# Hybrid transformer layer with linear attention, routed experts and softmax attention

A Trainium2 kernel in raw Bass, and a series of changes to it. Each change is traced through the code, then its result is given.

The kernel runs a linear attention stage, two expert stages and a softmax attention stage on 16 tiles of 128 tokens, held in `X`, `H` and `work`. Each stage runs in one or more `nc.Block()` sections with one instruction queue per engine, and semaphores order the queues. In the softmax stage, `project` normalises `X`, projects queries and keys, splits each into three bf16 parts in `parts`, and stores them to `q_parts` and `k_parts` in DRAM. The sync engine loads them back into `qst` and `kst`, one group of four heads at a time. `attend` then fills `probs` through `ACT.Exp` and normalises the weighted values into `ctxb`.

## The inputs

The reference program's inputs, by name, type and shape:

~~~text
L0_attn_a_x: float32 [2, 1024, 128]
L0_attn_a_Wq: float32 [128, 128]
L0_attn_a_Wk: float32 [128, 128]
L0_attn_a_Wv: float32 [128, 128]
L0_attn_a_Wo: float32 [128, 128]
L0_attn_a_bo: float32 [128]
L0_attn_b_Wq: float32 [128, 128]
L0_attn_b_bq: float32 [128]
L0_attn_b_Wk: float32 [128, 128]
L0_attn_b_bk: float32 [128]
L0_attn_b_Wv: float32 [128, 128]
L0_attn_b_bv: float32 [128]
L0_attn_b_Wo: float32 [128, 128]
L0_attn_b_bo: float32 [128]
L0_attn_b_gamma: float32 [128]
L0_attn_b_beta: float32 [128]
L0_ffn_router_w: float32 [128, 8]
L0_ffn_router_b: float32 [8]
L0_ffn_w1: float32 [8, 128, 1024]
L0_ffn_w2: float32 [8, 512, 128]
~~~

## The kernel

This version passes the check below. Parts that the changes do not touch are left out, as marked.

~~~python
from contextlib import ExitStack
import concourse.bass as bass
from concourse import mybir
F32 = mybir.dt.float32
BF16 = mybir.dt.bfloat16
I32 = mybir.dt.int32
ACT = mybir.ActivationFunctionType
ALU = mybir.AluOpType
AX_X = mybir.AxisListType.X
P = 128
BATCH, SEQ = 2, 1024
NT = BATCH * SEQ // P
CH = SEQ // P
LN_EPS = 1e-5
EXPERTS, FFN = 8, 512
FJ = FFN // P
BLOCKS = NT + EXPERTS - 1
HEADS, DK = 16, 8
HG = 4
QH = 512
PARTS = 3
PRODUCTS = [(a, b) for a in range(PARTS) for b in range(PARTS - a)]
PROWS = len(PRODUCTS) * DK
SHIFT_ROW = 2 * PROWS
ROWS = SHIFT_ROW + PARTS
SCALE = (1.0 / DK) ** 0.5
HGROUPS = HEADS // HG
UNITS = BATCH * SEQ // QH
KT = SEQ // P
QT = QH // P
def constants():
# ... lines 32 to 34 left out
    rows = [
        np.eye(P),
        (p[:, None] < p[None, :]),
        np.tile(EXPERTS - e, (P, 1)),
        np.tile(P * np.arange(NT), (P, 1)),
        np.tile((e[None, :] <= e[:, None]).reshape(1, -1), (P, 1)),
        np.tile(np.arange(BLOCKS), (P, 1)),
    ]
    return np.ascontiguousarray(np.concatenate(rows, axis=1).astype(np.float32))
CONST_COLS = 2 * P + EXPERTS + NT + EXPERTS * EXPERTS + BLOCKS
def hybrid_layer(nc, x, a_wq, a_wk, a_wv, a_wo, a_bo, b_wq, b_bq, b_wk, b_bk, b_wv, b_bv, b_wo, b_bo,
                 b_gamma, b_beta, router_w, router_b, w1, w2, consts, out):
    with ExitStack() as ctx:
        def sb(name, shape, dt=F32):
            return ctx.enter_context(nc.sbuf_tensor(name, shape, dt))
        scope = [ctx]
        used = []
        def sem(name):
            used.append(scope[-1].enter_context(nc.semaphore(name)))
            return used[-1]
        def own(stack):
            return lambda name, shape, dt=F32: stack.enter_context(nc.sbuf_tensor(name, shape, dt))
        def dram(name, shape, dt):
            return nc.dram_tensor(name, shape, dt, kind="Internal").ap()
        psum = ctx.enter_context(nc.psum_tensor("psum", [P, 8, 512], F32))
        banks = [psum[:, n, :] for n in range(8)]
        X = sb("X", [P, NT, P])
        H = sb("H", [P, NT, P])
        work = sb("work", [P, NT, P])
        tab = sb("tab", [P, CONST_COLS])
        ident = tab[:, 0:P]
        before = tab[:, P:2 * P]
        at = 2 * P
# ... lines 68 to 86 left out
        brow = sb("brow", [P, 4, P])
        stats = sb("stats", [P, NT, 6])
        mean = sb("mean", [P, NT])
        var = sb("var", [P, NT])
# ... lines 91 to 94 left out
        w1_in, w2_in, bw_in = sem("w1_in"), sem("w2_in"), sem("bw_in")
        pad_in = sem("pad_in")
        scattered = sem("scattered")
        gathered = [sem(f"gathered{g}") for g in range(4)]
        slots_dram = dram("slots", [BLOCKS * P, P], F32)
        ys_dram = dram("ys", [BLOCKS * P, P], F32)
        qd = dram("q_parts", [len(PRODUCTS), BATCH * P, SEQ], BF16)
        kd = dram("k_parts", [len(PRODUCTS), BATCH * P, SEQ], BF16)
        def tile_of(t, i):
            return t[:, bass.ds(i, 1), :].rearrange("p a b -> p (a b)")
        def linker(eng, done):
            count = [0]
            def link(ins):
                count[0] += 1
                ins.then_inc(done, 1)
                eng.wait_ge(done, count[0])
            return link
        def norm_stats(dve, link, src, stats_done, var_ready, std_ready):
            for t in range(NT):
                dve.bn_stats(stats[:, t, :], src[:, t, :]).then_inc(stats_done, 1)
            dve.wait_ge(stats_done, NT)
            link(dve.tensor_tensor(mean[:], stats[:, :, 1], stats[:, :, 4], ALU.add))
            link(dve.tensor_scalar(mean[:], mean[:], 0.5, None, ALU.mult))
            link(dve.tensor_tensor(ln_a[:], stats[:, :, 1], stats[:, :, 4], ALU.subtract))
            link(dve.scalar_tensor_tensor(ln_a[:], ln_a[:], 0.25, ln_a[:], ALU.mult, ALU.mult))
            link(dve.tensor_tensor(ln_b[:], stats[:, :, 2], stats[:, :, 5], ALU.add))
            link(dve.scalar_tensor_tensor(var[:], ln_b[:], 1.0 / P, ln_a[:], ALU.mult, ALU.add))
            dve.tensor_scalar(var[:], var[:], LN_EPS, None, ALU.add).then_inc(var_ready, 1)
            dve.wait_ge(std_ready, 1)
            link(dve.reciprocal(rstd[:], ln_a[:]))
            link(dve.tensor_tensor(ln_b[:], rstd[:], rstd[:], ALU.mult))
            link(dve.tensor_tensor(ln_b[:], ln_b[:], var[:], ALU.mult))
            link(dve.tensor_scalar(ln_b[:], ln_b[:], -0.5, 1.5, ALU.mult, ALU.add))
            link(dve.tensor_tensor(rstd[:], rstd[:], ln_b[:], ALU.mult))
        def norm_sqrt(act, var_ready, std_ready):
            act.wait_ge(var_ready, 1)
            act.activation(ln_a[:], var[:], ACT.Sqrt).then_inc(std_ready, 1)
        def normed(dve, dst, src, t):
            return dve.tensor_scalar(dst, src, mean[:, t:t + 1], rstd[:, t:t + 1], ALU.subtract, ALU.mult)
        def linear_attention(sb):
            VX = P + 1
# ... lines 136 to 154 left out
            wT_done, wT_copied, wp_done, wp_copied = (sem(f"a_{n}") for n in ("wT", "wTc", "wp", "wpc"))
            link_d, stats_done, var_ready, std_ready = (sem(f"a_{n}") for n in ("link", "stats", "var", "std"))
            hn_ready, t_done, hT_ready, g_done, v_done = (sem(f"a_{n}") for n in ("hn", "t", "hT", "g", "v"))
            gT_ready, vx_ready, s_done, sT_ready, sTm_ready = (sem(f"a_{n}") for n in ("gT", "vx", "s", "sT", "sTm"))
            bd_done, o_done, o_stored, state_ready, ones_ready = (
                sem(f"a_{n}") for n in ("bd", "o", "os", "state", "ones"))
            fin, zero_ready = sem("a_fin"), sem("a_zero")
            with nc.Block() as block:
                @block.sync
                def _(sp):
                    xt = x.rearrange("b (t p) c -> p (b t) c", p=P)
                    sp.dma_start(X[:], xt).then_inc(x_in, 16)
                    sp.dma_start(tab[:], consts).then_inc(const_in, 16)
                    for n, w in enumerate((a_wq, a_wk, a_wv, a_wo)):
                        sp.dma_start(aw[:, n, :], w).then_inc(aw_in, 16)
                    sp.dma_start(abo_sb[:], a_bo.partition_broadcast(P)).then_inc(aw_in, 16)
                    sp.dma_start(rw_sb[:], router_w).then_inc(bw_in, 16)
                    sp.dma_start(rb_sb[:], router_b.partition_broadcast(P)).then_inc(bw_in, 16)
                    for n, w in enumerate((b_wq, b_wk, b_wv, b_wo)):
                        sp.dma_start(bw_sb[:, n, :], w).then_inc(bw_in, 16)
                    for n, v in enumerate((b_bq, b_bk)):
                        sp.dma_start(bcol[:, n:n + 1], v.rearrange("(c o) -> c o", o=1)).then_inc(bw_in, 16)
                    for n, v in enumerate((b_bv, b_bo, b_gamma, b_beta)):
                        sp.dma_start(brow[:, n, :], v.partition_broadcast(P)).then_inc(bw_in, 16)
                    sp.wait_ge(zero_ready, 1)
                    sp.dma_start(slots_dram.rearrange("(n p) c -> p n c", p=P),
                                 zero_pad[:].unsqueeze(1).broadcast_to([P, BLOCKS, P])).then_inc(pad_in, 16)
                    sp.dma_start(w1_sb[:], w1.rearrange("e c n -> c e n")).then_inc(w1_in, 16)
                    sp.dma_start(w2_sb[:], w2.rearrange("e (j p) c -> p e j c", p=P)).then_inc(w2_in, 16)
                @block.gpsimd
                def _(pool):
                    pool.memset(zero_pad[:], 0.0).then_inc(zero_ready, 1)
                    pool.memset(neg_ones[:], -1.0)
                    pool.memset(ones_bf[:], 1.0)
                    pool.memset(vx[:], 1.0).then_inc(ones_ready, 1)
                    pool.wait_ge(x_in, 16)
                    pool.wait_ge(cast_done, 4)
                    with pool.Fori(0, CH) as i:
                        for b in range(BATCH):
                            n = i * 2 + b + 1
                            pool.wait_ge(sT_ready, n)
                            pool.tensor_tensor(sTm[:, b, :], sT[:, b, :], keep_less_1[:], ALU.add
                                               ).then_inc(sTm_ready, 1)
                @block.vector
                def _(dve):
                    link = linker(dve, link_d)
                    dve.wait_ge(const_in, 16)
                    dve.tensor_copy(ident_bf[:], ident).then_inc(cast_done, 1)
                    dve.tensor_copy(before_bf[:], before).then_inc(cast_done, 1)
                    link(dve.tensor_tensor(keep[:], before, ident, ALU.add))
# ... lines 205 to 208 left out
                    norm_stats(dve, link, X, stats_done, var_ready, std_ready)
                    dve.wait_ge(ones_ready, 1)
                    with dve.Fori(0, CH) as i:
                        for b in range(BATCH):
# ... lines 213 to 251 left out
                def _(act):
                    act.wait_ge(wT_done, 1)
                    act.activation(woT[:], banks[0][:, 0:P], ACT.Copy).then_inc(wT_copied, 1)
                    act.wait_ge(wp_done, 1)
                    act.activation(gmat[:], banks[1][:, 0:P], ACT.Copy, scale=0.01).then_inc(wp_copied, 1)
                    act.activation(vmat[:], banks[1][:, P:2 * P], ACT.Copy).then_inc(wp_copied, 1)
                    norm_sqrt(act, var_ready, std_ready)
                    with act.Fori(0, CH) as i:
                        for b in range(BATCH):
                            act.wait_ge(t_done, i * 2 + b + 1)
                            act.activation(hT[:, b, :], banks[4 * b][:, 0:P], ACT.Copy).then_inc(hT_ready, 1)
                        for b in range(BATCH):
                            act.wait_ge(g_done, i * 2 + b + 1)
                            act.activation(gT[:, b, :], banks[4 * b + 1][:, 0:P], ACT.Copy).then_inc(gT_ready, 1)
                @block.tensor
                def _(pe):
                    pe.wait_ge(const_in, 16)
                    pe.wait_ge(aw_in, 16 * 5)
                    pe.transpose(banks[0][:, 0:P], aw[:, 3, :], ident).then_inc(wT_done, 1)
                    pe.matmul(banks[1][:, 0:P], aw[:, 0, :], aw[:, 1, :], start=True, stop=True)
                    pe.wait_ge(wT_copied, 1)
                    pe.matmul(banks[1][:, P:2 * P], aw[:, 2, :], woT[:], start=True, stop=True
                              ).then_inc(wp_done, 1)
                    pe.wait_ge(wp_copied, 2)
                    pe.wait_ge(ones_ready, 1)
                    with pe.Fori(0, CH) as i:
                        for b in range(BATCH):
                            pe.wait_ge(hn_ready, i * 2 + b + 1)
                            pe.transpose(banks[4 * b][:, 0:P], hn[:, b, :], ident).then_inc(t_done, 1)
                        for b in range(BATCH):
                            n = i * 2 + b + 1
# ... lines 283 to 305 left out
        def experts(layer, own_sb):
            tag = f"f{layer}"
            def sb(name, shape, dt=F32):
                return own_sb(f"{tag}_{name}", shape, dt)
# ... lines 310 to 346 left out
            def inside(n, lo=0):
                return not isinstance(n, int) or lo <= n < BLOCKS
            with nc.Block() as block:
                @block.vector
                def _(dve):
# ... lines 352 to 391 left out
                    dve.tensor_copy(slot_i[:], slot_f[:]).then_inc(slots_ready, 1)
                    def step(n, s, stored):
                        if inside(n + 1):
                            dve.wait_ge(xt_done, n + 2)
                            dve.tensor_copy(xT[:, 1 - s, :], banks[5][:, 0:P]).then_inc(xT_ready, 1)
                        if inside(n):
# ... lines 398 to 400 left out
                        if inside(n - 2):
                            dve.wait_ge(y_done, n - 1)
                            if inside(n - 2, 2):
                                dve.wait_ge(y_out[s], (stored - 1) * 16)
                            dve.tensor_copy(yout[:, s, :], banks[6][:, 0:P]).then_inc(y_ready, 1)
                    dve.wait_ge(xt_done, 1)
                    dve.tensor_copy(xT[:, 0, :], banks[5][:, 0:P]).then_inc(xT_ready, 1)
                    steps(dve, step)
# ... lines 409 to 414 left out
                def _(act):
                    norm_sqrt(act, var_ready, std_ready)
                    for g in range(NT // 4):
                        act.wait_ge(t_done, g + 1)
                        act.activation(hT_g[:, g % 2, :], banks[g % 2][:], ACT.Copy).then_inc(t_copied, 1)
                    act.wait_ge(e_in, 1)
                    act.activation(rt_a[:], rt_a[:], ACT.Exp).then_inc(e_done, 1)
                    def step(n, s, stored):
                        if inside(n):
                            act.wait_ge(up_done, n + 1)
                            act.activation(up[:, s, :], banks[2 * s][:], ACT.Silu).then_inc(up_ready, 1)
                        if inside(n - 1):
                            act.wait_ge(gt_done, n)
                            act.activation(gatedT[:, 1 - s, :], banks[4][:], ACT.Copy).then_inc(gT_ready, 1)
                    steps(act, step)
                @block.tensor
                def _(pe):
# ... lines 432 to 440 left out
                    for g in range(NT // 4):
                        pe.wait_ge(h_ready, 4 * g + 4)
                        for k in range(4):
                            last = pe.transpose(banks[g % 2][:, k * P:(k + 1) * P], H[:, 4 * g + k, :], ident)
                        last.then_inc(t_done, 1)
                        if g:
                            logits(g - 1)
                    logits(NT // 4 - 1)
                    pe.wait_ge(oh_ready, 1)
                    ohf = onehot_bf[:].rearrange("p t e -> p (t e)")
                    pe.matmul(banks[4][:, 0:NT * EXPERTS], ones_bf[:], ohf, start=True, stop=True)
                    pe.matmul(banks[3][:, 0:NT * EXPERTS], before_bf[:], ohf, start=True, stop=False)
                    for t in range(NT - 1):
                        last = pe.matmul(banks[3][:, (t + 1) * EXPERTS:NT * EXPERTS], ones_bf[:],
                                         onehot_bf[:, t:t + 1, :].broadcast_to([P, NT - 1 - t, EXPERTS]),
                                         start=False, stop=(t == NT - 2))
                    last.then_inc(r_done, 1)
                    pe.wait_ge(w1_in, 16)
                    pe.wait_ge(w2_in, 16)
                    def expert_of(n):
                        return pe.value_load(owner[0:1, bass.ds(n, 1)], min_val=0, max_val=EXPERTS - 1)
                    def enter(s, use):
                        pe.wait_ge(xin_ready[s], use * 16)
                        pe.transpose(banks[5][:, 0:P], xin[:, s, :], ident).then_inc(xt_done, 1)
                    def step(n, s, stored):
                        if inside(n):
                            e = expert_of(n)
                            pe.wait_ge(xT_ready, n + 1)
                            for half in range(2):
                                last = pe.matmul(banks[2 * s + half][:], xT[:, s, :],
                                                 w1_sb[:, bass.ds(e, 1), half * FFN:(half + 1) * FFN]
                                                 .rearrange("p a n -> p (a n)"), start=True, stop=True)
                            last.then_inc(up_done, 1)
                        if inside(n + 1):
                            enter(1 - s, stored + 1 + s)
                        if inside(n - 1):
                            pe.wait_ge(gated_ready, n)
                            if inside(n - 1, 1):
                                pe.wait_ge(gT_ready, n - 1)
                            for j in range(FJ):
                                last = pe.transpose(banks[4][:, j * P:(j + 1) * P],
                                                    gated[:, 1 - s, j * P:(j + 1) * P], ident)
                            last.then_inc(gt_done, 1)
                        if inside(n - 2):
                            e = expert_of(n - 2)
                            pe.wait_ge(gT_ready, n - 1)
                            if inside(n - 2, 1):
                                pe.wait_ge(y_ready, n - 2)
                            for j in range(FJ):
                                last = pe.matmul(banks[6][:, 0:P], gatedT[:, s, j * P:(j + 1) * P],
                                                 w2_sb[:, bass.ds(e, 1), j, :].rearrange("p a n -> p (a n)"),
                                                 start=(j == 0), stop=(j == FJ - 1))
                            last.then_inc(y_done, 1)
                    enter(0, 1)
                    steps(pe, step)
                @block.gpsimd
                def _(pool):
                    pool.wait_ge(pad_in, 16)
                    pool.wait_ge(slots_ready, 1)
                    pool.wait_ge(h_ready, NT)
                    for t in range(NT):
                        pool.indirect_dma_start(slots_dram, bass.IndirectOffsetOnAxis(slot_i[:, t:t + 1], 0),
                                                H[:, t, :], None).then_inc(scattered, 16)
                    pool.wait_ge(y_out[0], 16 * (BLOCKS - BLOCKS // 2))
                    pool.wait_ge(y_out[1], 16 * (BLOCKS // 2))
                    for t in range(NT):
                        pool.indirect_dma_start(work[:, t, :], None, ys_dram,
                                                bass.IndirectOffsetOnAxis(slot_i[:, t:t + 1], 0)
                                                ).then_inc(gathered[t // 4], 16)
                @block.sync
                def _(sp):
                    sp.wait_ge(scattered, 16 * NT * (layer + 1))
                    for s in range(2):
                        sp.dma_start(xin[:, s, :], slots_dram[s * P:(s + 1) * P, :]).then_inc(xin_ready[s], 16)
                    def step(n, s, stored):
                        if inside(n + 2):
                            sp.wait_ge(xt_done, n + 1)
                            sp.dma_start(xin[:, s, :], slots_dram[bass.ds((n + 2) * P, P), :]
                                         ).then_inc(xin_ready[s], 16)
                        if inside(n - 2):
                            sp.wait_ge(y_ready, n - 1)
                            sp.dma_start(ys_dram[bass.ds((n - 2) * P, P), :], yout[:, s, :]).then_inc(y_out[s], 16)
                    steps(sp, step)
        def softmax_attention(stack):
            sb = own(stack)
            ctxb = sb("ctxb", [P, NT, P])
            vall = sb("vall", [P, BATCH, KT, P])
            hT_g = sb("b_hT", [P, 2, 4 * P])
            qst = sb("qst", [P, UNITS, HG, QH], BF16)
            kst = sb("kst", [P, BATCH, 2, SEQ], BF16)
            parts = sb("parts", [P, 2, 2, PARTS, QH], BF16)
            q_in = [sem(f"q_in{s}") for s in range(UNITS)]
            k_in = [sem(f"k_in{b}") for b in range(BATCH)]
            qsrc = qd.rearrange("m (g pair r d) t -> m g pair r d t", pair=2, r=2, d=DK)
            ksrc = kd.rearrange("m (g pair r d) t -> m g pair r d t", pair=2, r=2, d=DK)
            LOADS = 4
            parts_out = [[sem(f"b_out{o}{s}") for s in range(2)] for o in range(2)]
            def stored(sp, b):
                for o in range(2):
                    for s in range(2):
                        sp.wait_ge(parts_out[o][s], 16 * PARTS * (b + 1))
            def load_q(sp, i, s):
                b, t0 = s // 2, s % 2 * QH
                for pair in range(2):
                    for r in range(2):
                        sp.dma_start(qst[PROWS * r:PROWS * (r + 1), s, 2 * pair + r, :],
                                     qsrc[:, bass.ds(i + b * HGROUPS, 1), pair, r, :, t0:t0 + QH]
                                     .rearrange("m g d t -> m (g d) t")).then_inc(q_in[s], 16)
            def load_k(sp, i, b):
                for pair in range(2):
                    for r in range(2):
                        sp.dma_start(kst[PROWS * r:PROWS * (r + 1), b, pair, :],
                                     ksrc[:, bass.ds(i + b * HGROUPS, 1), pair, r, :, :]
                                     .rearrange("m g d t -> m (g d) t")).then_inc(k_in[b], 16)
            def project(sb):
                full = sb("full", [P, 2, 2, QH])
                rest = sb("rest", [P, 2, 2, QH])
                link_d, stats_done, var_ready, std_ready, h_ready = (
                    sem(f"b_{n}") for n in ("link", "stats", "var", "std", "h"))
                t_done, t_copied, qk_done, v_done, head_ready, rest_ready, mid_ready, low_ready, v_ready = (
                    sem(f"b_{n}") for n in ("t", "tc", "qk", "v", "hd", "rs", "md", "lw", "vr"))
                ones_ready = sem("b_ones")
                NG = NT // 4
                with nc.Block() as block:
                    @block.gpsimd
                    def _(pool):
                        pool.memset(kst[SHIFT_ROW:P], 1.0).then_inc(ones_ready, 1)
                        pool.wait_ge(ones_ready, 1)
                        for s in range(UNITS):
                            pool.memset(qst[:, s], 0.0).then_inc(ones_ready, 1)
                    @block.vector
                    def _(dve):
                        link = linker(dve, link_d)
                        norm_stats(dve, link, X, stats_done, var_ready, std_ready)
                        for t in range(NT):
                            normed(dve, H[:, t, :], X[:, t, :], t).then_inc(h_ready, 1)
                        def split(n):
                            g, o = n // 2, n % 2
                            dve.wait_ge(head_ready, n + 1)
                            dve.tensor_tensor(rest[:, o, g % 2, :], full[:, o, g % 2, :],
                                              parts[:, o, g % 2, 0, :], ALU.subtract).then_inc(rest_ready, 1)
                        def low(n):
                            g, o = n // 2, n % 2
                            dve.wait_ge(mid_ready, n + 1)
                            dve.tensor_tensor(parts[:, o, g % 2, 2, :], rest[:, o, g % 2, :],
                                              parts[:, o, g % 2, 1, :], ALU.subtract).then_inc(low_ready, 1)
                        for n in range(2 * NG):
                            g = n // 2
# ... lines 589 to 599 left out
                    def _(act):
# ... lines 601 to 604 left out
                        def head(n):
                            g, o = n // 2, n % 2
                            act.wait_ge(qk_done, n + 1)
                            if g >= 2:
                                act.wait_ge(parts_out[o][g % 2], 16 * PARTS * (g // 2))
                                act.wait_ge(low_ready, n - 3)
                            src = banks[2 + o + 3 * (g % 2)]
                            act.activation(full[:, o, g % 2, :], src, ACT.Identity, bias=bcol[:, o:o + 1])
                            act.activation(parts[:, o, g % 2, 0, :], src, ACT.Identity,
                                           bias=bcol[:, o:o + 1]).then_inc(head_ready, 1)
                        def middle(n):
                            g, o = n // 2, n % 2
                            act.wait_ge(rest_ready, n + 1)
                            act.activation(parts[:, o, g % 2, 1, :], rest[:, o, g % 2, :], ACT.Copy
                                           ).then_inc(mid_ready, 1)
                        turned(0)
# ... lines 621 to 628 left out
                    def _(pe):
                        def turn(g):
                            pe.wait_ge(h_ready, 4 * g + 4)
                            for k in range(4):
                                last = pe.transpose(banks[g % 2][:, k * P:(k + 1) * P], H[:, 4 * g + k, :], ident)
                            last.then_inc(t_done, 1)
                        turn(0)
                        for g in range(NG):
                            if g + 1 < NG:
                                turn(g + 1)
                            pe.wait_ge(t_copied, g + 1)
                            base = 2 + 3 * (g % 2)
                            for o in range(2):
                                if g >= 2:
                                    pe.wait_ge(head_ready, 2 * (g - 2) + o + 1)
                                pe.matmul(banks[base + o], bw_sb[:, o, :], hT_g[:, g % 2, :], start=True, stop=True
                                          ).then_inc(qk_done, 1)
                            if g >= 2:
                                pe.wait_ge(v_ready, g - 1)
                            for k in range(4):
                                last = pe.matmul(banks[base + 2][:, k * P:(k + 1) * P],
                                                 hT_g[:, g % 2, k * P:(k + 1) * P], bw_sb[:, 2, :],
                                                 start=True, stop=True)
                            last.then_inc(v_done, 1)
                    @block.sync
                    def _(sp):
                        def store(n):
                            g, o = n // 2, n % 2
                            sp.wait_ge(low_ready, n + 1)
                            b, t0 = g // 2, g % 2 * QH
                            m = 0
                            for part in range(PARTS):
                                times = PARTS - part
                                dst = (qd, kd)[o][m:m + times, b * P:(b + 1) * P, t0:t0 + QH]
                                src = (parts[:, o, g % 2, part:part + 1, :].broadcast_to([P, times, QH]) if o == 0
                                       else parts[:, o, g % 2, 0:times, :])
                                sp.dma_start(dst.rearrange("m c t -> c m t"), src).then_inc(parts_out[o][g % 2], 16)
                                m += times
                        for n in range(NG):
                            store(n)
                        sp.wait_ge(ones_ready, 1 + UNITS)
                        stored(sp, 0)
                        load_k(sp, 0, 0)
                        load_q(sp, 0, 0)
                        load_q(sp, 0, 1)
                        for n in range(NG, 2 * NG):
                            store(n)
            def attend(sb):
                vst = sb("vst", [P, BATCH, KT, HG, 32])
                probs = sb("probs", [P, 4, HG, QH])
                shift = sb("shift", [P, 2, QT, HG])
                shift_rest = sb("shift_rest", [P, QT, HG])
                once = sb("once", [P, QT, HG])
                shift_parts = sb("shift_parts", [P, QT, HG, PARTS], BF16)
                shift_rows = sb("shift_rows", [HG * PARTS, 2, QH], BF16)
                ctxT = sb("ctxT", [P, QH])
                rden = sb("b_rden", [P, 2, QT, HG])
                shift_in = [sem(f"shift_in{s}") for s in range(UNITS)]
                v_staged = [sem(f"v_staged{b}") for b in range(BATCH)]
                act_filled, act_drained, dve_filled, dve_drained, values_done = (
                    sem(f"at_{n}") for n in ("af", "ad", "df", "dd", "values"))
                shift_link, parts_ready = sem("sh_link"), sem("sh_parts")
                ctxT_ready, rden_ready, v_clear = (sem(f"cx_{n}") for n in ("T", "rden", "vclear"))
                ACT_RING, DVE_RING, VALUE_BANK = 3, 2, banks[7]
                MAX_TILES = QT * HG
                PER_STEP = MAX_TILES // KT
                PER_UNIT = KT * HG + 1
                def schedule(first, last):
                    for s in range(UNITS):
                        for kt in range(KT):
                            ahead = s + 1 if kt < KT // 2 else s + 2
                            tile = (kt + KT // 2) % KT * PER_STEP
                            for j in range(HG):
                                yield "score", s, kt, j
                                if kt == 1 and j == 1 and (s or not first):
                                    yield "context", s - 1, 0, 0
                                if j % 2 == 0 and not (last and ahead >= UNITS):
                                    yield "max", ahead, tile + j // 2, 0
                            if kt:
# ... lines 708 to 710 left out
                            if kt == 2 and (s or not first):
                                yield "turn", s - 1, 0, 0
                            if kt == 5 and not (last and s == UNITS - 1):
                                yield "rows", s + 1, 0, 0
                opening = [("max", 0, n, 0) for n in range(MAX_TILES)]
                opening += [("rows", 0, 0, 0)] + [("max", 1, n, 0) for n in range(MAX_TILES // 2)]
                closing = [("values", UNITS - 1, KT - 1, 0), ("context", UNITS - 1, 0, 0), ("turn", UNITS - 1, 0, 0)]
                def numbered(work, to_act, to_dve):
                    out, scored = [], {}
# ... lines 720 to 735 left out
                GROUP_ACT, GROUP_DVE = act_end - to_act, dve_end - to_dve
# ... lines 737 to 740 left out
                def in_group(work, i, repeat=1):
                    for kind, s, a, j, place in work:
# ... lines 743 to 745 left out
                        place = repeat * size + (place - size) if ring == DVE_RING else place + (repeat - 1) * size
                        yield kind, i + s // UNITS, s % UNITS, i * UNITS + s, a, j, place, bank
                def rounds(eng, step):
                    for w in in_group(opening, 0):
                        step(*w)
                    for w in in_group(first_group, 0):
                        step(*w)
                    with eng.Fori(1, HGROUPS - 1) as i:
                        for w in in_group(middle_group, i, i):
                            step(*w)
# ... lines 756 to 761 left out
                with nc.Block() as block:
                    @block.sync
                    def _(sp):
                        def load_shift(count, s):
                            sp.wait_ge(act_drained, count)
                            for j in range(HG):
                                sp.dma_start(qst[SHIFT_ROW:ROWS, s, j, :],
                                             shift_rows[j * PARTS:(j + 1) * PARTS, s % 2, :]
                                             ).then_inc(shift_in[s], 16)
                        def group(i, last):
                            for s in range(UNITS):
                                u = i * UNITS + s
                                if not (last and s == UNITS - 1):
                                    load_shift(1 + u * PER_UNIT + 6 * HG + 1, (s + 1) % UNITS)
                                if not last:
                                    sp.wait_ge(values_done, u * KT + KT)
                                    if s % 2:
                                        load_k(sp, i + 1, s // 2)
                                    load_q(sp, i + 1, s)
                        stored(sp, 1)
                        load_k(sp, 0, 1)
                        load_q(sp, 0, 2)
                        load_q(sp, 0, 3)
                        load_shift(1, 0)
                        with sp.Fori(0, HGROUPS - 1) as i:
                            group(i, False)
                        group(HGROUPS - 1, True)
                    @block.gpsimd
                    def _(pool):
                        pool.memset(once[:], 1.0).then_inc(v_clear, 1)
                        pool.memset(vst[:], 0.0).then_inc(v_clear, 1)
                        pool.wait_ge(v_clear, 2)
                        pool.memset(vst[:, :, :, :, DK:DK + 1], 1.0).then_inc(v_clear, 1)
                        def stage(i, b):
                            pool.tensor_copy(vst[:, b, :, :, 0:DK],
                                             vall[:, b, :, bass.ds(i * HG * DK, HG * DK)]
                                             .rearrange("p t (h d) -> p t h d", h=HG)).then_inc(v_staged[b], 1)
                        def make_shift(u, s, place):
# ... lines 800 to 811 left out
                        def group(i, first, last):
                            for s in range(UNITS):
                                u = i * UNITS + s
                                if not (last and s == UNITS - 1):
                                    make_shift(u + 1, (s + 1) % UNITS, 2 * MAX_TILES + u * (MAX_TILES + 1))
                                if s == 0 and not first:
                                    pool.wait_ge(values_done, u * KT)
# ... lines 819 to 825 left out
                        group(0, True, False)
                        with pool.Fori(1, HGROUPS - 1) as i:
                            group(i, False, False)
                        group(HGROUPS - 1, False, True)
                        pool.tensor_tensor(H[:], H[:], brow[:, 1:2, :].broadcast_to([P, NT, P]), ALU.add)
                    @block.vector
                    def _(dve):
                        def step(kind, i, s, u, a, j, place, bank):
                            if kind == "max":
                                dve.wait_ge(dve_filled, place + 1)
                                dve.tensor_reduce(shift[:, s % 2, a // HG, a % HG:a % HG + 1],
                                                  bank.rearrange("p k n -> p (k n)"), AX_X, ALU.max, negate=True
                                                  ).then_inc(dve_drained, 1)
                            elif kind == "turn":
                                dve.wait_ge(dve_filled, place + 1)
                                turned = bank[:, 0, :].rearrange("p (q h d) -> p q h d", q=QT, h=HG)
                                dve.reciprocal(rden[:, s % 2], turned[:, :, :, DK]).then_inc(rden_ready, 1)
                                dve.wait_ge(rden_ready, u + 1)
                                dve.tensor_tensor(ctxb[:, QT * s:QT * (s + 1), bass.ds(i * HG * DK, HG * DK)]
                                                  .rearrange("p q (h d) -> p q h d", h=HG),
                                                  turned[:, :, :, 0:DK],
                                                  rden[:, s % 2].unsqueeze(3).broadcast_to([P, QT, HG, DK]), ALU.mult
                                                  ).then_inc(dve_drained, 1)
                        rounds(dve, step)
                    @block.scalar
                    def _(act):
                        def step(kind, i, s, u, a, j, place, bank):
                            if kind == "score":
                                act.wait_ge(act_filled, place + 1)
                                if j == 0 and positive(u * KT + a - 3):
                                    act.wait_ge(values_done, u * KT + a - 3)
                                act.activation(probs[:, a % 4, j, :], bank, ACT.Exp, scale=SCALE
                                               ).then_inc(act_drained, 1)
                            elif kind == "rows":
                                act.wait_ge(act_filled, place + 1)
                                act.activation(shift_rows[:, s % 2, :], bank[0:HG * PARTS, :].bitcast(BF16)[:, 0:QH],
                                               ACT.Copy).then_inc(act_drained, 1)
                            elif kind == "context":
                                act.wait_ge(values_done, u * KT + KT)
                                act.activation(ctxT[:], VALUE_BANK, ACT.Copy).then_inc(ctxT_ready, 1)
                        rounds(act, step)
# ... lines 867 to 919 left out
            def output():
                link_d, stats_done, var_ready, std_ready = (sem(f"o_{n}") for n in ("link", "stats", "var", "std"))
                t_done, t_copied, p_done, y_ready, n_ready = (sem(f"o_{n}") for n in ("t", "tc", "p", "y", "n"))
                NG = NT // 4
                with nc.Block() as block:
                    @block.vector
                    def _(dve):
                        link = linker(dve, link_d)
                        for g in range(NG):
                            dve.wait_ge(p_done, g + 1)
                            dve.tensor_tensor(work[:, 4 * g:4 * g + 4, :],
                                              banks[2 + g % 2].rearrange("p (t c) -> p t c", t=4),
                                              H[:, 4 * g:4 * g + 4, :], ALU.add).then_inc(y_ready, 1)
                        dve.wait_ge(y_ready, NG)
                        norm_stats(dve, link, work, stats_done, var_ready, std_ready)
                        for t in range(NT):
                            normed(dve, H[:, t, :], work[:, t, :], t).then_inc(n_ready, 1)
                        dve.wait_ge(n_ready, NT)
                        link(dve.tensor_tensor(H[:], H[:], brow[:, 2:3, :].broadcast_to([P, NT, P]), ALU.mult))
                        link(dve.tensor_tensor(H[:], H[:], brow[:, 3:4, :].broadcast_to([P, NT, P]), ALU.add))
                        link(dve.tensor_tensor(X[:], X[:], H[:], ALU.add))
                    @block.scalar
                    def _(act):
                        for g in range(NG):
                            act.wait_ge(t_done, g + 1)
                            act.activation(hT_g[:, g % 2, :], banks[g % 2], ACT.Copy).then_inc(t_copied, 1)
                        norm_sqrt(act, var_ready, std_ready)
                    @block.tensor
                    def _(pe):
                        def turn(g):
                            for k in range(4):
                                last = pe.transpose(banks[g % 2][:, k * P:(k + 1) * P], ctxb[:, 4 * g + k, :], ident)
                            last.then_inc(t_done, 1)
                        turn(0)
                        for g in range(NG):
                            if g + 1 < NG:
                                turn(g + 1)
                            pe.wait_ge(t_copied, g + 1)
                            if g >= 2:
                                pe.wait_ge(y_ready, g - 1)
                            for k in range(4):
                                last = pe.matmul(banks[2 + g % 2][:, k * P:(k + 1) * P],
                                                 hT_g[:, g % 2, k * P:(k + 1) * P], bw_sb[:, 3, :],
                                                 start=True, stop=True)
                            last.then_inc(p_done, 1)
# ... lines 965 to 970 left out
        used.clear()
        with ExitStack() as semaphores:
            scope.append(semaphores)
            with ExitStack() as stack:
# ... lines 975 to 979 left out
                def _(sp):
                    for s in used:
                        sp.sem_clear(s)
# ... lines 983 to 990 left out
            def _(sp):
                sp.dma_start(out.rearrange("b (t p) c -> p (b t) c", p=P), X[:]).then_inc(final, 16)
                sp.wait_ge(final, 16)
_INS = ["L0_attn_a_x", "L0_attn_a_Wq", "L0_attn_a_Wk", "L0_attn_a_Wv", "L0_attn_a_Wo", "L0_attn_a_bo",
# ... lines 995 to 997 left out
def kernel(**inputs):
# ... lines 999 to 1004 left out
    args = [nc.dram_tensor(name, a.shape, mybir.dt.from_np(a.dtype), kind="ExternalInput").ap()
            for name, a in arrays.items()]
    out = nc.dram_tensor("out", inputs["L0_attn_a_x"].shape, F32, kind="ExternalOutput").ap()
# ... lines 1008 to 1011 left out
~~~

## The check

Each version is built for the chip and then run in the instruction-level simulator with its race detector on. The run must end, and the outputs must be finite and agree with the reference within bounds. A version can fail by a data race (a PSUM bank conflict among them), a semaphore race, a deadlock, NaN or inf, wrong values, a read of memory that it has not written, or a refusal by the build. The simulator fills memory that was never written with NaN and refuses most reads of bytes that still belong to an earlier tile.

## Change 1, to the kernel above

~~~diff
--- before.py
+++ after.py
@@ -110,8 +110,10 @@
                 eng.wait_ge(done, count[0])
             return link
         def norm_stats(dve, link, src, stats_done, var_ready, std_ready):
-            for t in range(NT):
-                dve.bn_stats(stats[:, t, :], src[:, t, :]).then_inc(stats_done, 1)
+            with dve.Fori(0, NT // 4) as i:
+                for k in range(4):
+                    dve.bn_stats(stats[:, bass.ds(i * 4 + k, 1), :].rearrange("p a b -> p (a b)"),
+                                 tile_of(src, i * 4 + k)).then_inc(stats_done, 1)
             dve.wait_ge(stats_done, NT)
             link(dve.tensor_tensor(mean[:], stats[:, :, 1], stats[:, :, 4], ALU.add))
             link(dve.tensor_scalar(mean[:], mean[:], 0.5, None, ALU.mult))
@@ -528,17 +530,11 @@
             hT_g = sb("b_hT", [P, 2, 4 * P])
             qst = sb("qst", [P, UNITS, HG, QH], BF16)
             kst = sb("kst", [P, BATCH, 2, SEQ], BF16)
-            parts = sb("parts", [P, 2, 2, PARTS, QH], BF16)
             q_in = [sem(f"q_in{s}") for s in range(UNITS)]
             k_in = [sem(f"k_in{b}") for b in range(BATCH)]
             qsrc = qd.rearrange("m (g pair r d) t -> m g pair r d t", pair=2, r=2, d=DK)
             ksrc = kd.rearrange("m (g pair r d) t -> m g pair r d t", pair=2, r=2, d=DK)
             LOADS = 4
-            parts_out = [[sem(f"b_out{o}{s}") for s in range(2)] for o in range(2)]
-            def stored(sp, b):
-                for o in range(2):
-                    for s in range(2):
-                        sp.wait_ge(parts_out[o][s], 16 * PARTS * (b + 1))
             def load_q(sp, i, s):
                 b, t0 = s // 2, s % 2 * QH
                 for pair in range(2):
@@ -555,17 +551,18 @@
             def project(sb):
                 full = sb("full", [P, 2, 2, QH])
                 rest = sb("rest", [P, 2, 2, QH])
+                parts = sb("parts", [P, 2, 2, PARTS, QH], BF16)
                 link_d, stats_done, var_ready, std_ready, h_ready = (
                     sem(f"b_{n}") for n in ("link", "stats", "var", "std", "h"))
                 t_done, t_copied, qk_done, v_done, head_ready, rest_ready, mid_ready, low_ready, v_ready = (
                     sem(f"b_{n}") for n in ("t", "tc", "qk", "v", "hd", "rs", "md", "lw", "vr"))
                 ones_ready = sem("b_ones")
+                parts_out = [[sem(f"b_out{o}{s}") for s in range(2)] for o in range(2)]
                 NG = NT // 4
                 with nc.Block() as block:
                     @block.gpsimd
                     def _(pool):
                         pool.memset(kst[SHIFT_ROW:P], 1.0).then_inc(ones_ready, 1)
-                        pool.wait_ge(ones_ready, 1)
                         for s in range(UNITS):
                             pool.memset(qst[:, s], 0.0).then_inc(ones_ready, 1)
                     @block.vector
@@ -664,15 +661,23 @@
                                        else parts[:, o, g % 2, 0:times, :])
                                 sp.dma_start(dst.rearrange("m c t -> c m t"), src).then_inc(parts_out[o][g % 2], 16)
                                 m += times
+                        def stored(b):
+                            for o in range(2):
+                                for s in range(2):
+                                    sp.wait_ge(parts_out[o][s], 16 * PARTS * (b + 1))
                         for n in range(NG):
                             store(n)
                         sp.wait_ge(ones_ready, 1 + UNITS)
-                        stored(sp, 0)
+                        stored(0)
                         load_k(sp, 0, 0)
                         load_q(sp, 0, 0)
                         load_q(sp, 0, 1)
                         for n in range(NG, 2 * NG):
                             store(n)
+                        stored(1)
+                        load_q(sp, 0, 2)
+                        load_k(sp, 0, 1)
+                        load_q(sp, 0, 3)
             def attend(sb):
                 vst = sb("vst", [P, BATCH, KT, HG, 32])
                 probs = sb("probs", [P, 4, HG, QH])
@@ -778,10 +783,6 @@
                                     if s % 2:
                                         load_k(sp, i + 1, s // 2)
                                     load_q(sp, i + 1, s)
-                        stored(sp, 1)
-                        load_k(sp, 0, 1)
-                        load_q(sp, 0, 2)
-                        load_q(sp, 0, 3)
                         load_shift(1, 0)
                         with sp.Fori(0, HGROUPS - 1) as i:
                             group(i, False)
~~~

The change puts the `bn_stats` calls in a hardware loop, moves `parts` and `parts_out` into `project`, drops a wait between the `kst` and `qst` memsets, and issues the second batch's first loads at the end of `project`. Two things are to be checked: whether every store has finished reading `parts` before its memory is reused, and whether every memset of `qst` and `kst` lands before the loads into them.

Each `store` adds three increments of 16 to `parts_out[o][g % 2]`. Two values of `g` share each semaphore, so each ends at 96. `stored(1)` waits for `16 * PARTS * 2`, which is 96, on all four, and the last three loads stand behind it. No store still reads `parts` when the sync queue of `project` ends.

Five memsets add 1 each to `ones_ready`, and `sp.wait_ge(ones_ready, 1 + UNITS)` asks for 5, so every load follows every memset. Among the memsets themselves, no wait remains.

`kst[SHIFT_ROW:P]` starts at partition 96 and spans 32 partitions. As the race detector counts them, each Q7 core takes 16 partitions from an instruction's first one on, so core 0 takes partitions 96 to 111 and core 1 the rest. `qst[:, s]` starts at partition 0, so there core 6 takes 96 to 111. The Trainium skill's GPSIMD Engine Reference states that consecutive Pool instructions are no barrier between the Q7 cores. Core 6 can therefore start on `qst[:, 0]` while core 0 still writes `kst`. The bytes differ, but two cores then write the same 16 partitions unordered, which is a race.

Verdict: it fails with a data race.

Result: the version failed with a data race.

~~~text
RaceCondition: Serialization hazard (Pool instruction with Q7 core 0 writing SBUF partitions 96-111 then Pool instruction with Q7 core 6 writing SBUF partitions 96-111): the earlier instruction is Pool instruction #65 and engine Pool is only synchronized with Pool instructions through #64 when the current instruction issues; two Q7 cores both reading, or both writing, the same 16 SBUF partitions at the same time can corrupt data and hang the Pool engine (seen on trn2 hardware). Make the Pool engine wait for the earlier instruction's completion before it issues the current one.
Earlier instruction:
I-1573 :  PL Memset out=[dt.bfloat16@kst_set+393216:[[4096, 32], [1, 4096]]] mode=Const constant=16256  update:S[b_ones]++1
Current instruction:
[cut]
~~~

## Change 2, to the kernel above

~~~diff
--- before.py
+++ after.py
@@ -110,8 +110,10 @@
                 eng.wait_ge(done, count[0])
             return link
         def norm_stats(dve, link, src, stats_done, var_ready, std_ready):
-            for t in range(NT):
-                dve.bn_stats(stats[:, t, :], src[:, t, :]).then_inc(stats_done, 1)
+            with dve.Fori(0, NT // 4) as i:
+                for k in range(4):
+                    dve.bn_stats(stats[:, bass.ds(i * 4 + k, 1), :].rearrange("p a b -> p (a b)"),
+                                 tile_of(src, i * 4 + k)).then_inc(stats_done, 1)
             dve.wait_ge(stats_done, NT)
             link(dve.tensor_tensor(mean[:], stats[:, :, 1], stats[:, :, 4], ALU.add))
             link(dve.tensor_scalar(mean[:], mean[:], 0.5, None, ALU.mult))
@@ -528,17 +530,11 @@
             hT_g = sb("b_hT", [P, 2, 4 * P])
             qst = sb("qst", [P, UNITS, HG, QH], BF16)
             kst = sb("kst", [P, BATCH, 2, SEQ], BF16)
-            parts = sb("parts", [P, 2, 2, PARTS, QH], BF16)
             q_in = [sem(f"q_in{s}") for s in range(UNITS)]
             k_in = [sem(f"k_in{b}") for b in range(BATCH)]
             qsrc = qd.rearrange("m (g pair r d) t -> m g pair r d t", pair=2, r=2, d=DK)
             ksrc = kd.rearrange("m (g pair r d) t -> m g pair r d t", pair=2, r=2, d=DK)
             LOADS = 4
-            parts_out = [[sem(f"b_out{o}{s}") for s in range(2)] for o in range(2)]
-            def stored(sp, b):
-                for o in range(2):
-                    for s in range(2):
-                        sp.wait_ge(parts_out[o][s], 16 * PARTS * (b + 1))
             def load_q(sp, i, s):
                 b, t0 = s // 2, s % 2 * QH
                 for pair in range(2):
@@ -555,11 +551,13 @@
             def project(sb):
                 full = sb("full", [P, 2, 2, QH])
                 rest = sb("rest", [P, 2, 2, QH])
+                parts = sb("parts", [P, 2, 2, PARTS, QH], BF16)
                 link_d, stats_done, var_ready, std_ready, h_ready = (
                     sem(f"b_{n}") for n in ("link", "stats", "var", "std", "h"))
                 t_done, t_copied, qk_done, v_done, head_ready, rest_ready, mid_ready, low_ready, v_ready = (
                     sem(f"b_{n}") for n in ("t", "tc", "qk", "v", "hd", "rs", "md", "lw", "vr"))
                 ones_ready = sem("b_ones")
+                parts_out = [[sem(f"b_out{o}{s}") for s in range(2)] for o in range(2)]
                 NG = NT // 4
                 with nc.Block() as block:
                     @block.gpsimd
@@ -664,10 +662,14 @@
                                        else parts[:, o, g % 2, 0:times, :])
                                 sp.dma_start(dst.rearrange("m c t -> c m t"), src).then_inc(parts_out[o][g % 2], 16)
                                 m += times
+                        def stored(b):
+                            for o in range(2):
+                                for s in range(2):
+                                    sp.wait_ge(parts_out[o][s], 16 * PARTS * (b + 1))
                         for n in range(NG):
                             store(n)
                         sp.wait_ge(ones_ready, 1 + UNITS)
-                        stored(sp, 0)
+                        stored(0)
                         load_k(sp, 0, 0)
                         load_q(sp, 0, 0)
                         load_q(sp, 0, 1)
@@ -778,10 +780,6 @@
                                     if s % 2:
                                         load_k(sp, i + 1, s // 2)
                                     load_q(sp, i + 1, s)
-                        stored(sp, 1)
-                        load_k(sp, 0, 1)
-                        load_q(sp, 0, 2)
-                        load_q(sp, 0, 3)
                         load_shift(1, 0)
                         with sp.Fori(0, HGROUPS - 1) as i:
                             group(i, False)
~~~

The change puts the `bn_stats` calls in a hardware loop, moves `parts`, `parts_out` and `stored` into `project`, and removes `stored(sp, 1)` and three loads from `attend`. Two things are to be checked: whether the second batch's stores finish reading `parts` before its memory is reused, and whether `q_in[2]`, `q_in[3]` and `k_in[1]` receive every increment that the first head group's waits count on.

`project` now takes `full`, `rest` and `parts` in that order: 8192, 8192 and 12288 bytes per partition. `attend` later takes `vst` (8192 bytes) and `probs` from the same space, so `probs[:, 1]` begins 16384 bytes in, where `parts` began. The stores of `g = 0` bring `parts_out[0][0]` to 48, and those of `g = 2` to 96. The highest printed wait, in `stored(0)` and in `head`, is 48. The `ACT.Exp` into `probs[:, a % 4, j, :]` waits for `act_filled` and `values_done`, never for `parts_out`. The later loads on SP's queue that come before this Exp do not help: those of `load_shift` span 3 partitions each, so by the Trainium skill's DMA page they run on 3 of the 16 engines that the store uses. At `a = 1` the Exp can overwrite `parts` while a store still reads it.

Each `load_q` or `load_k` adds 64. The only calls left for `q_in[2]`, `q_in[3]` and `k_in[1]` pass `i + 1` and stand behind `values_done` of at least 24, so head group 0 gets none. That second fault comes later: `ahead` reaches unit 2 only from `kt = 4` of unit 0, and the Exp above belongs to `kt = 1`.

Verdict: it fails with a data race.

Result: the version failed with a data race.

~~~text
RaceCondition: Single-core race (core 0)
WRITE(probs) without proper synchronization with prior op READ(parts) that updates b_out00 to 64, but this WRITE only waited on b_out00 >= 48. The prior op is SDMA packets on HWDGE queue of SP (qSPDynamicHW) engines 0,1,2,3,4,5,6,7,8,9,10,11,12,13,14,15 (#92 on engine 0).
Prior Instruction I-1881 :  SP DMACopy wait:S[b_lw]>=5 out=[dt.bfloat16@q_parts_set+131072:[[1024, 128], [262144, 3], [1, 512]]] in=[dt.bfloat16@parts_set:[[6144, 128], [0, 3], [1, 512]]] queue=qSPDynamicHW mode=Copy oob_is_err=True cce_op=AluOpType.bypass single_packet=False ant_dge_precooked=True  update:S[b_out00]+=16
[cut]
~~~

## Change 3, to the kernel above

~~~diff
--- before.py
+++ after.py
@@ -110,8 +110,10 @@
                 eng.wait_ge(done, count[0])
             return link
         def norm_stats(dve, link, src, stats_done, var_ready, std_ready):
-            for t in range(NT):
-                dve.bn_stats(stats[:, t, :], src[:, t, :]).then_inc(stats_done, 1)
+            with dve.Fori(0, NT // 4) as i:
+                for k in range(4):
+                    dve.bn_stats(stats[:, bass.ds(i * 4 + k, 1), :].rearrange("p a b -> p (a b)"),
+                                 tile_of(src, i * 4 + k)).then_inc(stats_done, 1)
             dve.wait_ge(stats_done, NT)
             link(dve.tensor_tensor(mean[:], stats[:, :, 1], stats[:, :, 4], ALU.add))
             link(dve.tensor_scalar(mean[:], mean[:], 0.5, None, ALU.mult))
~~~

The change replaces the unrolled `bn_stats` calls in `norm_stats` with a hardware loop of `NT // 4` rounds, four calls each, indexed through `bass.ds` and `tile_of`. Two things are to be checked: whether `i * 4 + k` takes each of the `NT` tiles once, with matching slices of `stats` and `src`, and whether `stats_done` reaches `NT` only when all of `stats` is written.

`NT` is 16, so `dve.Fori(0, NT // 4)` makes four rounds with `i` from 0 to 3, and `k` runs from 0 to 3 in each. `i * 4 + k` takes 0 to 15, each once and in rising order. `stats[:, bass.ds(i * 4 + k, 1), :]` is one tile of six values, and the `rearrange` folds the dimension of size 1 away. `tile_of(src, i * 4 + k)` does the same for the 128 columns of the same tile. Each call has the operands of `stats[:, t, :]` and `src[:, t, :]` with `t = i * 4 + k`.

Every call carries `.then_inc(stats_done, 1)`, which fires when that call completes. Four rounds of four give 16, the total of the unrolled form, and `dve.wait_ge(stats_done, NT)` asks for 16. It passes only with all of `stats` written, and the first reader, the add into `mean`, comes after it. The calls write disjoint slices and read only `src`, so they need no wait between rounds. In `output`, `dve.wait_ge(y_ready, NG)` still precedes the whole loop.

Verdict: it passes the check.

Result: the version passed the check.

## Change 4, to the kernel above

~~~diff
--- before.py
+++ after.py
@@ -564,10 +564,7 @@
                 with nc.Block() as block:
                     @block.gpsimd
                     def _(pool):
-                        pool.memset(kst[SHIFT_ROW:P], 1.0).then_inc(ones_ready, 1)
-                        pool.wait_ge(ones_ready, 1)
-                        for s in range(UNITS):
-                            pool.memset(qst[:, s], 0.0).then_inc(ones_ready, 1)
+                        pool.memset(kst[:], 1.0).then_inc(ones_ready, 1)
                     @block.vector
                     def _(dve):
                         link = linker(dve, link_d)
@@ -664,10 +661,14 @@
                                        else parts[:, o, g % 2, 0:times, :])
                                 sp.dma_start(dst.rearrange("m c t -> c m t"), src).then_inc(parts_out[o][g % 2], 16)
                                 m += times
+                        def stored(b):
+                            for o in range(2):
+                                for s in range(2):
+                                    sp.wait_ge(parts_out[o][s], 16 * PARTS * (b + 1))
                         for n in range(NG):
                             store(n)
-                        sp.wait_ge(ones_ready, 1 + UNITS)
-                        stored(sp, 0)
+                        sp.wait_ge(ones_ready, 1)
+                        stored(0)
                         load_k(sp, 0, 0)
                         load_q(sp, 0, 0)
                         load_q(sp, 0, 1)
~~~

The change fills all of `kst` with ones in one memset, removes the zero memsets of `qst`, lowers the `ones_ready` wait to 1, and adds a local `stored`. Two things are to be checked: whether the `kst` memset lands before any `load_k` writes there, and whether every row of `qst` that a score matmul reads holds its loaded value or zero.

The single memset fills all 128 rows of `kst` and adds 1 to `ones_ready`. SP waits for 1 before `load_k(sp, 0, 0)`, and every other `load_k` is later on that queue. The loads overwrite rows 0 to 95 for both pairs, and rows 96 to 127 keep their ones. The local `stored(b)` makes the same waits as before, and `attend` still finds the outer `stored(sp, 1)`. This place holds.

`load_q` writes `qst[PROWS * r:PROWS * (r + 1), s, 2 * pair + r, :]`, with `PROWS` equal to 48. For head 0 of a unit it fills rows 0 to 47, and `load_shift` fills rows 96 to 98. With the memsets gone, no printed line writes rows 48 to 95 of that head.

The Trainium skill's SBUF page says an operand takes its partitions from dim 0 alone, in steps of one row. A score operand with rows 0 to 47 and 96 to 98 therefore spans 48 to 95 too. Those bytes of `qst` still belong to earlier buffers, so the simulator refuses the read. On a chip they would multiply the other head's keys, which share `kst[:, b, pair, :]`, and spoil the score.

Verdict: it reads memory that it has not written, or goes out of bounds.

Result: the version read memory that it had not written, or went out of bounds.

~~~text
RuntimeError: Attempt to read data for sbuf tensor qst (id: 72) accessed memory that's potentially conflicting with
  - f0_gatedT (line 56, 
~~~
